# A change to a kernel

A Trainium2 kernel in raw Bass for eight cores. Each change is traced through the code before it is run; then its result is given, and at the end why.

## The inputs

From the reference program:

~~~python
kernel_name = 'mk_sandwich_d1_jaxref_1024_e43c6b'
def setup_inputs(seed: int = 0):
    np.random.seed(seed)
    _w = jnp.asarray
    def _L0_attn_setup():
        import jax, jax.numpy as jnp
        import numpy as np
        B, T, C, NH = (32, 512, 1024, 16)
        DH = C // NH
        def _rope_tables(seq_len, dim):
            inv = 1.0 / 10000.0 ** (np.arange(0, dim, 2, dtype=np.float32) / dim)
            freqs = np.arange(seq_len, dtype=np.float32)[:, None] * inv[None, :]
            return (jnp.asarray(np.cos(freqs)), jnp.asarray(np.sin(freqs)))
        def _apply_rope(x, cos, sin):
            b, t, h, d = x.shape
            d2 = d // 2
            xv = x.reshape(b, t, h, d2, 2)
            x0, x1 = (xv[..., 0], xv[..., 1])
            c = cos[None, :t, None, :]
            s = sin[None, :t, None, :]
            o0 = x0 * c - x1 * s
            o1 = x0 * s + x1 * c
            return jnp.stack([o0, o1], axis=-1).reshape(b, t, h, d)
        key = jax.random.key(seed)
        ks = jax.random.split(key, 5)
        scale = 0.02
        return {'x': jax.random.normal(ks[0], (B, T, C), dtype=jnp.float32), 'Wq': jax.random.normal(ks[1], (C, C), dtype=jnp.float32) * scale, 'Wk': jax.random.normal(ks[2], (C, C), dtype=jnp.float32) * scale, 'Wv': jax.random.normal(ks[3], (C, C), dtype=jnp.float32) * scale, 'Wo': jax.random.normal(ks[4], (C, C), dtype=jnp.float32) * scale}
    _L0_attn_in = _L0_attn_setup()
    def _L0_ffn_setup():
        import jax, jax.numpy as jnp
        import numpy as np
        B, N, D = (4, 2048, 1024)
        SPARSITY = 0.01
        key = jax.random.key(seed)
        k1, k2, k3 = jax.random.split(key, 3)
        x = jax.random.normal(k1, (B, N, D), dtype=jnp.float32)
        spatial = jax.random.normal(k2, (D, D), dtype=jnp.float32) * 0.02
        freq = jnp.fft.fft(spatial, axis=-1)
        k = int(D * SPARSITY)
        mag = jnp.abs(freq)
        kth = jax.lax.top_k(mag, k)[0][:, -1:]
        w_sparse = jnp.where(mag >= kth, freq, 0.0 + 0j)
        bias = jax.random.normal(k3, (D,), dtype=jnp.float32) * 0.01
        return {'x': x, 'w_freq_real': jnp.real(w_sparse).astype(jnp.float32), 'w_freq_imag': jnp.imag(w_sparse).astype(jnp.float32), 'bias': bias}
    _L0_ffn_in = _L0_ffn_setup()
    _d = {
        "L0_attn_x": _L0_attn_in["x"],
        "L0_attn_Wq": _L0_attn_in["Wq"],
        "L0_attn_Wk": _L0_attn_in["Wk"],
        "L0_attn_Wv": _L0_attn_in["Wv"],
        "L0_attn_Wo": _L0_attn_in["Wo"],
        "L0_ffn_w_freq_real": _L0_ffn_in["w_freq_real"],
        "L0_ffn_w_freq_imag": _L0_ffn_in["w_freq_imag"],
        "L0_ffn_bias": _L0_ffn_in["bias"],
    }
    _x0 = _d["L0_attn_x"]
    _d["L0_attn_x"] = jax.random.normal(jax.random.fold_in(jax.random.key(seed), 1), (8, 2048, 1024), dtype=_x0.dtype)
    del _x0
    return _d
~~~

## The kernel

This version passes the check below.

~~~python
import numpy as np
import ml_dtypes
import concourse.bass as bass
import concourse.mybir as mybir
from concourse.bass_utils import run_bass_kernel_spmd
from contextlib import ExitStack
F32, BF16 = mybir.dt.float32, mybir.dt.bfloat16
AF, ALU = mybir.ActivationFunctionType, mybir.AluOpType
bfd = ml_dtypes.bfloat16
T, D, NH, DH = 2048, 1024, 16, 64
NT = T // 128
NC = D // 128
QG = 512
NQG = T // QG
TCQ = QG // 128
EPS = 1e-5
NSL = 12
NB = 4
NX = 3
HS = NT // 2
def host_constants():
    i = np.arange(513)
    ang = 2.0 * np.pi * np.outer(i, np.arange(D)) / D
    edge = np.where((i == 0) | (i == 512), 0.5, 1.0)[:, None]
    C = (edge * np.cos(ang[:, 0:513]) / 32.0)
    Sn = np.sin(ang[0:512, 0:512]) / 32.0
    ct = np.ascontiguousarray(C[0:512].reshape(4, 128, 513).transpose(1, 0, 2).reshape(128, 2052).astype(bfd))
    st = np.ascontiguousarray(Sn.reshape(4, 128, 512).transpose(1, 0, 2).reshape(128, 2048).astype(bfd))
    crow = np.ascontiguousarray(C[512:513].astype(bfd))
    inv = 1.0 / 10000.0 ** (np.arange(0, DH, 2, dtype=np.float32) / DH)
    freqs = np.arange(T, dtype=np.float32)[:, None] * inv[None, :]
    cosT = np.cos(freqs); sinT = np.sin(freqs)
    cosTt = np.ascontiguousarray(cosT.reshape(NT, 128, 32).transpose(1, 0, 2).reshape(128, NT * 32))
    sgn = np.concatenate([-sinT, sinT], axis=1)
    sinTt = np.ascontiguousarray(sgn.reshape(NT, 128, 64).transpose(1, 0, 2).reshape(128, NT * 64))
    ones128 = np.ones((1, 128), dtype=bfd)
    ident = np.eye(128, dtype=bfd)
    return ct, st, crow, ident, cosTt, sinTt, ones128
def feature_order():
    p = np.arange(D)
    return np.where(p <= 512, p, 1536 - p)
def mirrored(W):
    i = np.arange(513); m = (D - i) % D
    G = np.stack([W[i][:, i].T, W[m][:, i].T, W[m][:, m].T, W[i][:, m].T])
    main = G[:, 0:512, 0:512].reshape(4, 4, 128, 4, 128).transpose(2, 3, 0, 1, 4)
    main = np.ascontiguousarray(main.reshape(128, 8192))
    dcol = np.ascontiguousarray(G[:, 0:512, 512].reshape(4, 4, 128).transpose(2, 0, 1).reshape(128, 16))
    orow = np.ascontiguousarray(G[:, 512, :].reshape(1, 2052))
    return main, dcol, orow
def perm_f_of_pos():
    p = np.arange(D); head = p // DH; r = p % DH
    return np.where(r < 32, head * DH + 2 * r, head * DH + 2 * (r - 32) + 1)
def build():
    nc = bass.Bass("TRN2", target_bir_lowering=False)
    H = lambda n, shp, dt=F32, kind="ExternalInput": nc.dram_tensor(n, shp, dt, kind=kind).ap()
    x_h = H("x", [T, D])
    wq_h = H("wqpt", [D, D]); wk_h = H("wkpt", [D, D])
    wv_h = H("wvt", [D, D]); wo_h = H("wot", [D, D])
    ct_h = H("ct", [128, 2052], BF16); st_h = H("st", [128, 2048], BF16); crow_h = H("crow", [1, 513], BF16)
    id_h = H("ident", [128, 128], BF16)
    wm_h = [H("wrm", [128, 8192]), H("wim", [128, 8192])]
    wd_h = [H("wrd", [128, 16]), H("wid", [128, 16])]
    wo1_h = [H("wro", [1, 2052]), H("wio", [1, 2052])]
    bias_h = H("biasrow", [1, D])
    cosT_h = H("cost", [128, NT * 32]); sinT_h = H("sint", [128, NT * 64])
    ones_h = H("ones128", [1, 128], BF16)
    out_h = H("out", [T, D], F32, kind="ExternalOutput")
    x_t = x_h.rearrange("(g p) c -> g p c", p=128)
    out_t = out_h.rearrange("(g p) c -> g p c", p=128)
    es = ExitStack(); E = es.enter_context
    sb = lambda n, shp, dt=BF16: E(nc.sbuf_tensor(n, shp, dt))
    U0 = sb("U0", [128, 16384])
    U1 = sb("U1", [128, 16384])
    U2 = sb("U2", [128, 24576])
    Msb = sb("Msb", [128, 8192])
    W0 = sb("W0", [128, 8192])
    W1 = sb("W1", [128, 8192])
    xs = sb("xs", [128, NB * 1024], F32)
    x1g = sb("x1g", [128, NX * 1024], F32)
    hr = sb("hr", [128, 2 * NB * 1024])
    rec = sb("rec", [128, QG], F32)
    bst = sb("bst", [128, NSL * 12], F32)
    mv = sb("mv", [128, NSL * 2], F32)
    vv = sb("vv", [128, NSL], F32)
    rstd = sb("rstd", [128, NSL], F32)
    nmr = sb("nmr", [128, NSL], F32)
    mhalf = sb("mhalf", [128, 1], F32)
    idb = sb("idb", [128, 128])
    csum = sb("csum", [128, NSL], F32)
    sum3, ngm3, sq3 = sb("sum3", [128, TCQ], F32), sb("ngm3", [128, TCQ], F32), sb("sq3", [128, TCQ], F32)
    rs3, nr3 = sb("rs3", [128, TCQ], F32), sb("nr3", [128, TCQ], F32)
    ccol = sb("ccol", [128, 16], F32)
    psA = E(nc.psum_tensor("psA", [128, 2048], F32))
    psB = E(nc.psum_tensor("psB", [128, 2048], F32))
    ps0, ps1 = psA[:, 0:1024], psA[:, 1024:2048]
    ps2, ps3 = psB[:, 0:1024], psB[:, 1024:2048]
    S = lambda n: E(nc.semaphore(n))
    d_tab, d_ones = S("d_tab"), S("d_ones")
    d_p0t, d_st, d_wedge = S("d_p0t"), S("d_st"), [S("d_wedge0"), S("d_wedge1")]
    d_wm = [S("d_wm0"), S("d_wm1")]
    d_wv = [S("d_wv0"), S("d_wv1")]
    d_wk, d_wq, d_wo, d_bias = S("d_wk"), S("d_wq"), S("d_wo"), S("d_bias")
    d_x = [S(f"d_x{i}") for i in range(NB)]
    d_id = S("d_id")
    d_xr = [S("d_xr0"), S("d_xr1")]
    d_xl = [S("d_xl0"), S("d_xl1")]
    d_rT = [S(f"d_rT{i}") for i in range(NB)]
    d_h2T = [S("d_h2T0"), S("d_h2T1")]
    d_h2L = [S(f"d_h2L{i}") for i in range(TCQ)]
    d_out = [S(f"d_out{i}") for i in range(NX)]
    t_m, t_tr, t_vp, t_kp, t_qp = S("t_m"), S("t_tr"), S("t_vp"), S("t_kp"), S("t_qp")
    t_sc, t_pv, t_op, t_ff = S("t_sc"), S("t_pv"), S("t_op"), S("t_ff")
    t_half = S("t_half")
    v_pq = S("v_pq")
    v_st, v_mv = S("v_st"), S("v_mv")
    v_hT, v_chunk = S("v_hT"), S("v_chunk")
    v_rs, v_rope = S("v_rs"), S("v_rope")
    v_rc, v_ot, v_x1, v_fin, v_last = S("v_rc"), S("v_ot"), S("v_x1"), S("v_fin"), S("v_last")
    a_m = S("a_m")
    a_h, a_vev, a_exp = S("a_h"), S("a_vev"), S("a_exp")
    a_sq, a_h2, a_y4 = S("a_sq"), S("a_h2"), S("a_y4")
    g_half, g_fold = S("g_half"), S("g_fold")
    g_m, g_const, g_qz = S("g_m"), S("g_const"), S("g_qz")
    g_var, g_rstd, g_nmr, g_h2, g_out = S("g_var"), S("g_rstd"), S("g_nmr"), S("g_h2"), S("g_out")
    g_c4, g_ngm3, g_rs3, g_nr3 = S("g_c4"), S("g_ngm3"), S("g_rs3"), S("g_nr3")
    hs, rop = hr[:, 0:4096], hr[:, 4096:8192]
    early = x1g[:].bitcast(BF16)
    cosb, sinb = early[:, 0:512], early[:, 512:1536]
    rsc = rec[:].bitcast(BF16)
    qz, biasb, onesb = hr[:, 0:2048], hr[0:1, 2048:3072], hr[0:1, 3072:3200]
    h2s, h2T = hr[:, 4096:6144], hr[:, 6144:8192]
    Wm = [xs[:, 0:2048], xs[:, 2048:4096]]
    tabC, tabS = early[:, 1536:6144], W0[:, 4096:8192]
    Ct, Crow = tabC[:, 0:2052], tabC[0:1, 2056:2569]
    St = tabS[:, 0:2048]
    F_v = [Msb[:, 2048 * i:2048 * i + 2048] for i in range(4)]
    X_v = [W1[:, 2048 * i:2048 * i + 2048] for i in range(4)]
    Fo = [tabC[0:1, 3096:3609], tabC[0:1, 3612:4124]]
    Fd_v = [tabC[:, 4128:4132], tabC[:, 4132:4136]]
    X_c = {0: tabC[:, 4136:4140], 3: tabC[:, 4140:4144]}
    X1e, X2e = tabS[0:1, 3080:3593], tabC[0:1, 2576:3088]
    Wd = [hr[:, 3200:3232].bitcast(F32), hr[:, 3232:3264].bitcast(F32)]
    Wo1 = xs[0:1, 0:2052]
    q_set = [hr[:, 4096:8192].bitcast(F32), xs[:, 0:2048]]
    quarter = lambda nb, k: q_set[nb % 2][:, 512 * k:512 * k + 512] if k < 4 else x1g[:, 0:512]
    edge_q = [quarter(0, 0)[0:1], quarter(0, 1)[0:1]]
    psG = [psB[:, 1024:1536], psB[:, 1536:2048]]
    SIZES = [5, 4, 4, 5] * 4 + [3, 5, 4] + [5, 4, 5, 4] * 4 + [3, 5, 5]
    FIRST = [sum(SIZES[:k]) for k in range(len(SIZES) + 1)]
    NPA, NPIECE = 19, len(SIZES)
    M_START = 4
    def units_by(i):
        return max(0, min(FIRST[-1], 20 * (i - M_START + 1) // 13))
    slot = lambda t, i, n: t[:, 1024 * (i % n):1024 * (i % n) + 1024]
    ps_of = lambda g: (ps0, ps1, ps2, ps3)[g % 4]
    psh_of = lambda g: ps0[:, 512 * (g % 2):512 * (g % 2) + 512].bitcast(BF16)
    psv_of = lambda g: (ps3, ps1, ps2)[g % 3]
    Vp = U2[:].rearrange("p (g c w j) -> p g c w j", c=NC, w=3, j=64)
    PT = xs[:].bitcast(BF16)[:, 4096:8192]
    pss_of = lambda i: (ps0, ps1)[i % 2]
    pv_of = lambda h: (ps2[:, 0:512], ps2[:, 512:1024])[h % 2]
    OT = [W0[:, 0:4096], W0[:, 4096:8192]]
    LASTQ = NQG - 1
    N14 = NT - 2
    late = U1[:].bitcast(F32)
    x1l = lambda n: slot(x1g, n, NX) if n < NT - 1 else late[:, 0:1024]
    h2s_of = lambda n: slot(h2s, n, 2) if n < N14 else U1[:, 4096 + 1024 * (n - N14):5120 + 1024 * (n - N14)]
    h2T_of = lambda n: slot(h2T, n, 2) if n < N14 else U1[:, 6144 + 1024 * (n - N14):7168 + 1024 * (n - N14)]
    xr_of = lambda n: slot(xs, n, 2) if n < N14 else slot(xs, n, NB)
    squares = U1[:, 2048:3072]
    sl3 = lambda t, tc: t[:, tc:tc + 1]
    y4_of = lambda tc: late[:, 4096 + 1024 * tc:5120 + 1024 * tc]
    ps_tail = lambda qg, tc: ps3 if qg < LASTQ else (ps0, ps1, ps2, ps3)[tc]
    def ln_of(which, n):
        qg, tc = n // TCQ, n % TCQ
        if qg < LASTQ:
            k = {2: (0, 2, 5, 8), 3: (1, 3, 6, 9), 4: (4, 7, 10, 11)}[which][tc]
        else:
            k = {2: (0, 1, 2, 3), 4: (4, 5, 6, 7)}[which][tc]
        return NT + 12 * qg + k
    sl1 = lambda t, n: t[:, n % NSL:n % NSL + 1]
    blk = E(nc.Block())
    @blk.sync
    def _(e):
        def xload1(g):
            if g >= NB:
                e.wait_ge(a_h, g - NB + 1)
            e.dma_start(out=slot(xs, g, NB), in_=x_t[g]).then_inc(d_x[g % NB], 16)
        def to_rT(r, U, g):
            e.wait_ge(v_rope, r + 1)
            e.dma_start(out=U[:].rearrange("p (c t) -> p c t", t=T)[:, :, 128 * g:128 * g + 128],
                        in_=slot(rop, r, NB).rearrange("p (c j) -> p c j", j=128),
                        transpose=True).then_inc(d_rT[r % NB], 16)
        for g in range(NT):
            xload1(g)
            if g == 0:
                e.dma_start(out=idb[:], in_=id_h[:]).then_inc(d_id, 16)
        for g in range(NT):
            to_rT(g, U1, g)
        def xload2(n):
            if n >= 2:
                e.wait_ge(v_x1, n - 1)
            e.dma_start(out=slot(xs, n, 2), in_=x_t[n]).then_inc(d_xr[n % 2], 16)
        for g in range(NT):
            if g == NT - 1:
                e.wait_ge(t_qp, NT)
                e.dma_start(out=St, in_=st_h[:]).then_inc(d_st, 16)
            to_rT(NT + g, U0, g)
        e.wait_ge(g_m, 16)
        xload2(0); xload2(1)
        def to_h2T(n):
            e.wait_ge(g_h2, n + 1)
            if n >= 2:
                e.wait_ge(t_ff, n - 1)
            e.dma_start(out=h2T_of(n).rearrange("p (c t) -> p c t", t=128),
                        in_=h2s_of(n).rearrange("p (c j) -> p c j", j=128),
                        transpose=True).then_inc(d_h2T[n % 2], 16)
            if n + 2 < N14:
                xload2(n + 2)
        def store(n):
            e.wait_ge(g_out, n + 1)
            e.dma_start(out=out_t[n], in_=x1l(n)).then_inc(d_out[n % NX], 16)
        for qg in range(LASTQ):
            n = TCQ * qg
            to_h2T(n); to_h2T(n + 1)
            store(n)
            to_h2T(n + 2)
            store(n + 1)
            to_h2T(n + 3)
            store(n + 2); store(n + 3)
        n = TCQ * LASTQ
        e.wait_ge(t_pv, NQG * NH * HS)
        for i in range(2):
            e.dma_start(out=xr_of(N14 + i), in_=x_t[N14 + i]).then_inc(d_xl[i], 16)
        for tc in range(TCQ):
            e.wait_ge(a_h2, tc + 1)
            e.dma_start(out=h2T_of(n + tc).rearrange("p (c t) -> p c t", t=128),
                        in_=h2s_of(n + tc).rearrange("p (c j) -> p c j", j=128),
                        transpose=True).then_inc(d_h2L[tc], 16)
        for tc in range(TCQ):
            e.wait_ge(v_last, tc + 1)
            e.dma_start(out=out_t[n + tc], in_=x1l(n + tc)).then_inc(d_out[(n + tc) % NX], 16)
        for i in range(NX):
            e.wait_ge(d_out[i], 16 * ((NT - 1 - i) // NX + 1))
    @blk.gpsimd
    def _(e):
        def wload(dst, src, sem):
            e.dma_start(out=dst.rearrange("p (r c) -> p r c", c=1024),
                        in_=src.rearrange("(r p) c -> p r c", p=128)).then_inc(sem, 16)
        e.memset(mhalf[:], -0.5).then_inc(g_const, 1)
        for k in range(2):
            e.dma_start(out=W0[:].rearrange("p (r c) -> p r c", c=1024)[:, :, 512 * k:512 * k + 512],
                        in_=wv_h.rearrange("(r p) c -> p r c", p=128)[:, :, 512 * k:512 * k + 512]).then_inc(d_wv[k], 16)
        def ln_scale(n):
            e.wait_ge(v_mv, n + 1)
            if n == 0:
                e.wait_ge(g_const, 1)
            m = mv[:, 2 * (n % NSL):2 * (n % NSL) + 2]
            e.tensor_scalar(sl1(vv, n), m[:, 1:2], EPS, None, ALU.add).then_inc(g_var, 1)
            e.wait_ge(g_var, n + 1)
            e.tensor_tensor(sl1(rstd, n), sl1(vv, n), mhalf[:], ALU.pow).then_inc(g_rstd, 1)
            e.wait_ge(g_rstd, n + 1)
            e.tensor_scalar(sl1(nmr, n), m[:, 0:1], sl1(rstd, n), -1.0, ALU.mult, ALU.mult).then_inc(g_nmr, 1)
        for g in range(NT):
            ln_scale(g)
            e.memset(Vp[:, g, :, 1, :], 1.0).then_inc(g_const, 1)
            if g == 7:
                wload(W1[:], wk_h, d_wk)
                e.dma_start(out=cosb[:], in_=cosT_h[:]).then_inc(d_tab, 16)
                e.dma_start(out=sinb[:], in_=sinT_h[:]).then_inc(d_tab, 16)
        def edge_fold(w):
            op = (ALU.add, ALU.subtract)[w]
            e.wait_ge(d_wedge[w], (48, 16)[w])
            if w == 0:
                e.tensor_tensor(Wd[0][:, 0:8], Wd[0][:, 0:8], Wd[0][:, 8:16], ALU.add)
                e.tensor_tensor(Wd[1][:, 0:8], Wd[1][:, 0:8], Wd[1][:, 8:16], ALU.subtract)
            e.tensor_tensor(Wo1[:, 0:1026], Wo1[:, 0:1026], Wo1[:, 1026:2052], op).then_inc(g_half, 1)
            e.wait_ge(g_half, w + 1)
            if w == 0:
                e.tensor_tensor(Fd_v[0], Wd[0][:, 0:4], Wd[0][:, 4:8], ALU.add).then_inc(g_fold, 1)
                e.tensor_tensor(Fd_v[1], Wd[1][:, 0:4], Wd[1][:, 4:8], ALU.add).then_inc(g_fold, 1)
                e.tensor_tensor(Fo[0], Wo1[:, 0:513], Wo1[:, 513:1026], ALU.add).then_inc(g_fold, 1)
            else:
                e.tensor_tensor(Fo[1][:, 0:512], Wo1[:, 0:512], Wo1[:, 513:1025], ALU.subtract).then_inc(g_fold, 1)
        def fold(b):
            db, w, blk_w = b // 2, b % 2, Wm[b % 2]
            e.wait_ge(d_wm[w], 16 * (db + 1))
            e.tensor_tensor(blk_w[:, 0:1024], blk_w[:, 0:1024], blk_w[:, 1024:2048],
                            (ALU.add, ALU.subtract)[w]).then_inc(g_half, 1)
            e.wait_ge(g_half, 3 + b)
            for i, op in (((0, ALU.add), (2, ALU.subtract)), ((1, ALU.add), (3, ALU.subtract)))[w]:
                e.tensor_tensor(F_v[i].rearrange("p (k d) -> p k d", d=512)[:, :, 128 * db:128 * db + 128],
                                blk_w[:, 0:512].rearrange("p (k d) -> p k d", d=128),
                                blk_w[:, 512:1024].rearrange("p (k d) -> p k d", d=128), op).then_inc(g_fold, 1)
        def q_half(hc):
            qg, h = hc // NH, hc % NH
            r0 = 64 * (h % 2)
            if h == 0:
                for i in range(NB):
                    e.wait_ge(d_rT[i], 16 * (NB + qg + 1))
            if hc >= NB:
                e.wait_ge(t_sc, HS * (hc - NB + 1))
            e.tensor_copy(qz[r0:r0 + 64, QG * (hc % NB):QG * (hc % NB) + QG],
                          U0[r0:r0 + 64, T * (h // 2) + QG * qg:T * (h // 2) + QG * qg + QG]).then_inc(g_qz, 1)
            e.wait_ge(g_qz, hc + 1)
        def after_oproj(n):
            qg, tc = n // TCQ, n % TCQ
            ln_scale(ln_of(2, n))
            m = ln_of(3, n)
            ln_scale(m)
            e.wait_ge(g_nmr, m + 1)
            if n == 0:
                e.wait_ge(t_m, NPIECE)
            if n >= 2:
                e.wait_ge(d_h2T[n % 2], 16 * (n // 2))
            e.tensor_scalar(h2s_of(n), x1l(n), sl1(rstd, m), sl1(nmr, m),
                            ALU.mult, ALU.add).then_inc(g_h2, 1)
            e.wait_ge(g_h2, n + 1)
        def after_ffn(n):
            qg, tc = n // TCQ, n % TCQ
            m = ln_of(4, n)
            ln_scale(m)
            e.wait_ge(g_nmr, m + 1)
            e.wait_ge(v_fin, n + 1)
            e.tensor_scalar(x1l(n), x1l(n), sl1(nmr, ln_of(2, n)), sl1(nmr, m),
                            ALU.add, ALU.add).then_inc(g_out, 1)
            e.wait_ge(g_out, n + 1)
        e.wait_ge(t_tr, NT)
        e.wait_ge(g_nmr, NT)
        e.wait_ge(g_const, NT + 1)
        for i in range(NB):
            zero = 64 * (1 - i % 2)
            e.memset(qz[zero:zero + 64, QG * i:QG * i + QG], 0.0).then_inc(g_const, 1)
            e.wait_ge(g_const, NT + i + 2)
        e.dma_start(out=onesb, in_=ones_h[:]).then_inc(d_ones, 16)
        e.dma_start(out=biasb, in_=bias_h[:]).then_inc(d_bias, 16)
        e.wait_ge(t_vp, NT)
        wload(W0[:], wq_h, d_wq)
        edge_fold(0)
        edge_fold(1)
        for b in range(8):
            fold(b)
        def m_rows(nb):
            r, q, t, p = quarter(nb, 0), quarter(nb, 1), quarter(nb, 3), quarter(nb, 4)
            up, dn = 1024 * nb, 1024 * (4 + nb)
            e.wait_ge(v_pq, 4 * nb + 4)
            e.tensor_tensor(Msb[:, up:up + 512], p, q, ALU.add).then_inc(g_m, 1)
            e.tensor_tensor(Msb[:, up + 513:up + 1024], p[:, 1:512], q[:, 1:512], ALU.subtract).then_inc(g_m, 1)
            e.tensor_tensor(Msb[:, dn:dn + 512], r, t, ALU.subtract).then_inc(g_m, 1)
            e.tensor_tensor(Msb[:, dn + 513:dn + 1024], r[:, 1:512], t[:, 1:512], ALU.add).then_inc(g_m, 1)
            e.wait_ge(g_m, 4 * nb + 4)
        def m_edges():
            mcol = Msb[:].rearrange("p (r c) -> p r c", c=1024)
            pa, pd = [ccol[:, 4 * k:4 * k + 4].rearrange("p (r c) -> p r c", c=1) for k in range(2)]
            e.wait_ge(a_m, NPIECE)
            e.tensor_tensor(mcol[:, 0:4, 512:513], pa, pd, ALU.add).then_inc(g_m, 1)
            e.tensor_tensor(mcol[:, 4:8, 512:513], pa, pd, ALU.subtract).then_inc(g_m, 1)
            e.wait_ge(g_m, 18)
            ae, be = edge_q
            e.tensor_tensor(Msb[0:1, 4096:4608], ae, be, ALU.subtract).then_inc(g_m, 1)
            e.tensor_tensor(Msb[0:1, 4609:5120], ae[:, 1:512], be[:, 1:512], ALU.add).then_inc(g_m, 1)
            e.tensor_copy(Msb[0:1, 4608:4609], ccol[0:1, 8:9]).then_inc(g_m, 1)
            e.wait_ge(g_m, 21)
            e.wait_ge(t_m, NPIECE)
            wload(W1[:], wo_h, d_wo)
        q_half(0); q_half(1); q_half(2)
        for qg in range(NQG):
            n = TCQ * (qg - 1)
            for h in range(NH):
                if NH * qg + h + 3 < NH * NQG:
                    q_half(NH * qg + h + 3)
                if qg == 0:
                    if h in (8, 10, 11, 12):
                        m_rows((8, 10, 11, 12).index(h))
                    elif h == 13:
                        m_edges()
                if qg > 0:
                    if h == 1:
                        after_oproj(n)
                    elif h == 3:
                        after_oproj(n + 1)
                    elif h == 5:
                        after_ffn(n)
                    elif h == 7:
                        after_oproj(n + 2)
                    elif h == 9:
                        after_ffn(n + 1)
                    elif h == 11:
                        after_oproj(n + 3)
                    elif h == 13:
                        after_ffn(n + 2)
                    elif h == 15:
                        after_ffn(n + 3)
        def last_shift(n):
            e.wait_ge(g_nmr, ln_of(4, n) + 1)
            e.tensor_tensor(sl1(csum, n), sl1(nmr, ln_of(2, n)), sl1(nmr, ln_of(4, n)), ALU.add).then_inc(g_c4, 1)
        n = TCQ * LASTQ
        def last_mean3(tc):
            e.wait_ge(v_x1, n + tc + 1)
            e.tensor_scalar(sl3(ngm3, tc), sl3(sum3, tc), -1.0 / D, None, ALU.mult).then_inc(g_ngm3, 1)
        def last_scale3(tc):
            e.wait_ge(a_sq, tc + 1)
            e.tensor_scalar(sl3(sq3, tc), sl3(sq3, tc), 1.0 / D, EPS, ALU.mult, ALU.add).then_inc(g_rs3, 1)
            e.wait_ge(g_rs3, 2 * tc + 1)
            e.tensor_tensor(sl3(rs3, tc), sl3(sq3, tc), mhalf[:], ALU.pow).then_inc(g_rs3, 1)
            e.wait_ge(g_rs3, 2 * tc + 2)
            e.wait_ge(g_ngm3, tc + 1)
            e.tensor_tensor(sl3(nr3, tc), sl3(ngm3, tc), sl3(rs3, tc), ALU.mult).then_inc(g_nr3, 1)
        ln_scale(ln_of(2, n))
        last_mean3(0)
        ln_scale(ln_of(2, n + 1))
        last_scale3(0)
        last_mean3(1)
        ln_scale(ln_of(2, n + 2))
        last_scale3(1)
        last_mean3(2)
        ln_scale(ln_of(2, n + 3))
        last_scale3(2)
        last_mean3(3)
        last_scale3(3)
        for tc in range(TCQ):
            ln_scale(ln_of(4, n + tc))
            last_shift(n + tc)
    @blk.tensor
    def _(e):
        def product_part(ps, i, b, m, stage, j):
            stat, mov, last_stat, last_mov, col = stage
            last = last_mov(i)
            rows = 128 if m == 128 else 1
            if j < 4:
                return e.matmul(ps[0:rows, 0:512], stat(i, b, m)(j), mov(i, j), start=(j == 0),
                                stop=(j == 3 and last is None))
            return e.matmul(ps[0:rows, 0:512], last_stat(i, b, m), last[:, 0:512], start=False, stop=True)
        def product_column(out, i, b, m, stage):
            stat, mov, last_stat, last_mov, col = stage
            last = last_mov(i)
            for j in range(4):
                ins = e.matmul(out, stat(i, b, m)(j), col(i, j), start=(j == 0), stop=(j == 3 and last is None))
            if last is not None:
                ins = e.matmul(out, last_stat(i, b, m), last[:, 512:513], start=False, stop=True)
            return ins
        ctc = lambda kc: Ct[:, 513 * kc:513 * kc + 512]
        stc = lambda kc: St[:, 512 * kc:512 * kc + 512]
        def statA(i, b, m):
            if m == 1:
                return lambda kc: Fd_v[i][:, kc:kc + 1]
            return lambda kc: F_v[i][:, 512 * kc + 128 * b:512 * kc + 128 * b + 128]
        def last_statA(i, b, m):
            f = Fo[0] if i == 0 else Fo[1]
            return f[:, 512:513] if m == 1 else f[:, 128 * b:128 * b + 128]
        movA = lambda i, kc: ctc(kc) if i in (0, 3) else stc(kc)
        colA = lambda i, kc: Ct[:, 513 * kc + 512:513 * kc + 513]
        last_movA = lambda i: Crow if i in (0, 3) else None
        def statB(i, b, m):
            if m == 1:
                return lambda kc: Ct[:, 513 * kc + 512:513 * kc + 513]
            if i < 2:
                return lambda kc: Ct[:, 513 * kc + 128 * b:513 * kc + 128 * b + 128]
            return lambda kc: St[:, 512 * kc + 128 * b:512 * kc + 128 * b + 128]
        def last_statB(i, b, m):
            return Crow[:, 512:513] if m == 1 else Crow[:, 128 * b:128 * b + 128]
        movB = lambda i, kc: X_v[i][:, 512 * kc:512 * kc + 512]
        colB = lambda i, kc: X_c[i][:, kc:kc + 1]
        last_movB = lambda i: (X1e, X2e)[i] if i < 2 else None
        A = (statA, movA, last_statA, last_movA, colA)
        B = (statB, movB, last_statB, last_movB, colB)
        def m_part(u):
            k = sum(1 for f in FIRST[1:] if f <= u)
            j, ps = u - FIRST[k], psG[k % 2]
            if j == 0:
                if k >= 2:
                    e.wait_ge(a_m, k - 1)
                if k == 1:
                    e.wait_ge(d_st, 16)
                if k == 0:
                    e.wait_ge(d_p0t, 32)
                    e.wait_ge(v_rope, 2 * NT)
                if k < 16 and k % 4 == 0:
                    e.wait_ge(g_fold, 4 + 4 * (k // 4 + 1))
                if k == NPA:
                    e.wait_ge(a_m, NPA)
            if k < 16:
                ins = product_part(ps, k % 4, k // 4, 128, A, j)
            elif k == 16:
                if j > 0:
                    return
                for db in range(4):
                    product_column(ps[:, db:db + 1], 0, db, 128, A)
                    product_column(ps[:, 4 + db:5 + db], 3, db, 128, A)
                product_column(ps[0:1, 8:9], 0, 4, 1, A).then_inc(t_m, 1)
                return
            elif k < NPA:
                ins = product_part(ps, k - 17, 4, 1, A, j)
            elif k < NPA + 16:
                ins = product_part(ps, (0, 3, 1, 2)[(k - NPA) % 4], (k - NPA) // 4, 128, B, j)
            elif k == NPA + 16:
                if j > 0:
                    return
                for nb in range(4):
                    product_column(ps[:, nb:nb + 1], 0, nb, 128, B)
                    product_column(ps[:, 4 + nb:5 + nb], 3, nb, 128, B)
                product_column(ps[0:1, 8:9], 0, 4, 1, B).then_inc(t_m, 1)
                return
            else:
                ins = product_part(ps, k - NPA - 17, 4, 1, B, j)
            if j == SIZES[k] - 1:
                ins.then_inc(t_m, 1)
        def proj_half(ps, g, W, ng):
            for kc in range(NC):
                ins = e.matmul(ps[:, 512 * ng:512 * ng + 512],
                               U0[:, T * kc + 128 * g:T * kc + 128 * g + 128],
                               W[:, 1024 * kc + 512 * ng:1024 * kc + 512 * ng + 512],
                               start=(kc == 0), stop=(kc == NC - 1))
            return ins
        def proj(ps, g, W):
            proj_half(ps, g, W, 0)
            return proj_half(ps, g, W, 1)
        def to_hT(g):
            e.wait_ge(a_h, g + 1)
            if g == 0:
                e.wait_ge(d_id, 16)
            if g >= 2:
                e.wait_ge(v_hT, g - 1)
            for c in range(NC):
                ins = e.transpose(psh_of(g)[:, 128 * c:128 * c + 128],
                                  slot(hs, g, NB)[:, 128 * c:128 * c + 128], idb[:])
            ins.then_inc(t_tr, 1)
        to_hT(0); to_hT(1)
        for ng in range(2):
            e.wait_ge(d_wv[ng], 16)
            for g in range(3):
                if ng == 0:
                    e.wait_ge(v_hT, g + 1)
                    if g < 2:
                        to_hT(g + 2)
                ins = proj_half(psv_of(g), g, W0, ng)
                if ng == 1:
                    ins.then_inc(t_vp, 1)
        for g in range(3, NT):
            if g + 1 < NT:
                to_hT(g + 1)
            e.wait_ge(v_hT, g + 1)
            e.wait_ge(a_vev, g - 2)
            proj(psv_of(g), g, W0).then_inc(t_vp, 1)
        e.wait_ge(d_wk, 16)
        for g in range(NT):
            if 1 <= g < 4:
                e.wait_ge(a_vev, NT - 3 + g)
            elif g >= 4:
                e.wait_ge(v_rope, g - 3)
            proj(ps_of(g), g, W1).then_inc(t_kp, 1)
        e.wait_ge(d_wq, 16)
        for g in range(NT):
            e.wait_ge(v_rope, NT + g - 3)
            proj(ps_of(g), g, W0).then_inc(t_qp, 1)
        NI = NQG * NH * HS
        def scores(i):
            hc, j = i // HS, i % HS
            h = hc % NH
            if j == 0:
                e.wait_ge(g_qz, hc + 1)
                if hc == 0:
                    e.wait_ge(g_const, NT + NB + 1)
            if i < 2:
                if i == 0:
                    for k in range(NB):
                        e.wait_ge(d_rT[k], 16 * (NT // NB))
                e.wait_ge(v_rope, NT + 13 + i)
            else:
                e.wait_ge(a_exp, i - 1)
            ps = pss_of(i)
            for k in range(2):
                kt = 2 * j + k
                ins = e.matmul(ps[:, 512 * k:512 * k + 512],
                               U1[:, T * (h // 2) + 128 * kt:T * (h // 2) + 128 * kt + 128],
                               qz[:, QG * (hc % NB):QG * (hc % NB) + QG], start=True, stop=True)
            ins.then_inc(t_sc, 1)
        def values(i):
            hc, j = i // HS, i % HS
            h = hc % NH
            pv = pv_of(hc)
            if j == 0:
                if hc >= 2:
                    e.wait_ge(v_ot, hc - 1)
                elif hc == 0:
                    e.wait_ge(a_vev, NT)
                    e.wait_ge(v_rope, NT + 15)
            e.wait_ge(a_exp, i + 1)
            for k in range(2):
                kt = 2 * j + k
                o = 1536 * kt + 192 * (h // 2) + 64 * (h % 2)
                ins = e.matmul(pv, U2[:, o:o + 128], PT[:, 1024 * (i % NB) + 512 * k:1024 * (i % NB) + 512 * k + 512],
                               start=(kt == 0), stop=(kt == NT - 1))
            ins.then_inc(t_pv, 1)
        def oproj_part(n, m):
            qg, tc = n // TCQ, n % TCQ
            ps, ng, kc = ps_tail(qg, tc), m // NC, m % NC
            if m == 0:
                if tc == 0:
                    e.wait_ge(v_ot, NH * (qg + 1))
                    if qg == 0:
                        e.wait_ge(d_wo, 16)
                        e.wait_ge(v_rope, 2 * NT)
                if tc == 0 and qg > 0:
                    e.wait_ge(v_fin, n)
                elif tc == 1:
                    e.wait_ge(v_x1, n)
                elif tc >= 2:
                    e.wait_ge(v_fin, n - 1)
            ins = e.matmul(ps[:, 512 * ng:512 * ng + 512],
                           OT[qg % 2][:, QG * kc + 128 * tc:QG * kc + 128 * tc + 128],
                           W1[:, 1024 * kc + 512 * ng:1024 * kc + 512 * ng + 512],
                           start=(kc == 0), stop=(kc == NC - 1))
            if m == 15:
                ins.then_inc(t_op, 1)
        def ffn_part(n, m):
            qg, tc = n // TCQ, n % TCQ
            ps, ng, kc = ps_tail(qg, tc), m // (NC + 1), m % (NC + 1)
            if m == 0:
                if qg < LASTQ:
                    e.wait_ge(d_h2T[n % 2], 16 * (n // 2 + 1))
                else:
                    e.wait_ge(d_h2L[tc], 16)
                if n == 0:
                    e.wait_ge(d_bias, 16)
                    e.wait_ge(d_ones, 16)
                    e.wait_ge(g_m, 21)
                if tc == 3 and qg < LASTQ:
                    e.wait_ge(v_fin, n)
                elif qg < LASTQ:
                    e.wait_ge(v_x1, n + 2)
                else:
                    e.wait_ge(v_x1, n + 1)
            half = ps[:, 512 * ng:512 * ng + 512]
            if kc < NC:
                ins = e.matmul(half, h2T_of(n)[:, 128 * kc:128 * kc + 128],
                               Msb[:, 1024 * kc + 512 * ng:1024 * kc + 512 * ng + 512],
                               start=(kc == 0), stop=False)
            else:
                ins = e.matmul(half, onesb, biasb[0:1, 512 * ng:512 * ng + 512],
                               start=False, stop=True)
            if m == 17:
                ins.then_inc(t_ff, 1)
            elif m == NC and qg == LASTQ:
                ins.then_inc(t_half, 1)
        def behind(s):
            phase, u = (s - 136) // 16, (s - 136) % 16
            if s < 128:
                for m in range(units_by(s - 1), units_by(s)):
                    m_part(m)
            if s < 136 or u >= 12:
                return
            n = TCQ * (phase // 8) + (0, 1, 0, 2, 1, 3, 2, 3)[phase % 8]
            if phase % 8 in (0, 1, 3, 5):
                for m in range(16 * u // 12, 16 * (u + 1) // 12):
                    oproj_part(n, m)
            else:
                per = 12 if n < TCQ * LASTQ - 1 else 6
                for m in range(18 * min(u, per) // per, 18 * min(u + 1, per) // per):
                    ffn_part(n, m)
        def last_oproj(tc, ms):
            n, ps = TCQ * LASTQ + tc, ps_tail(LASTQ, tc)
            for m in ms:
                ng, kc = m // NC, m % NC
                if m == 0:
                    e.wait_ge(v_ot, NH * NQG - 1)
                    if tc < 2:
                        e.wait_ge(a_exp, NI - 1 + tc)
                    elif tc == 3:
                        e.wait_ge(v_fin, TCQ * LASTQ)
                if kc == NC - 1:
                    e.wait_ge(v_chunk, tc + 1)
                if tc == 2 and m == NC:
                    e.wait_ge(v_chunk, TCQ)
                ins = e.matmul(ps[:, 512 * ng:512 * ng + 512],
                               OT[LASTQ % 2][:, QG * kc + 128 * tc:QG * kc + 128 * tc + 128],
                               W1[:, 1024 * kc + 512 * ng:1024 * kc + 512 * ng + 512],
                               start=(kc == 0), stop=(kc == NC - 1))
            if ms[-1] == 15:
                ins.then_inc(t_op, 1)
        scores(0); scores(1)
        for i in range(NI):
            if i + 2 < NI:
                scores(i + 2)
            if i == NI - 1:
                last_oproj(0, range(0, 5))
            values(i)
            behind(i)
        n = TCQ * LASTQ
        last_oproj(0, (5, 6, 8, 9, 10, 11, 12, 13, 14, 7, 15))
        for tc in range(1, TCQ):
            last_oproj(tc, range(16))
        for tc in range(TCQ):
            for m in range(18):
                ffn_part(n + tc, m)
    @blk.vector
    def _(e):
        def ln_stats(n, src, halves=((None, 0), (None, 0))):
            b = bst[:, 12 * (n % NSL):12 * (n % NSL) + 12]
            if n >= NSL:
                e.wait_ge(g_nmr, n - NSL + 1)
            if halves[0][0] is not None:
                e.wait_ge(*halves[0])
            e.bn_stats(b[:, 0:6], src[:, 0:512])
            if halves[1][0] is not None:
                e.wait_ge(*halves[1])
            e.bn_stats(b[:, 6:12], src[:, 512:1024]).then_inc(v_st, 1)
            e.wait_ge(v_st, n + 1)
            e.bn_aggr(mv[:, 2 * (n % NSL):2 * (n % NSL) + 2], b).then_inc(v_mv, 1)
        def ln_hoist(g):
            e.wait_ge(d_x[g % NB], 16 * (g // NB + 1))
            ln_stats(g, slot(xs, g, NB))
        def rope(r, ps_view, out_tile, g, done):
            ct = cosb[:, 32 * g:32 * g + 32].rearrange("p (a b) -> p a b", a=1).to_broadcast((128, 32, 32))
            st = sinb[:, 64 * g:64 * g + 64].rearrange("p (a two b) -> p a two b", a=1, two=2)
            x3 = ps_view.rearrange("p (h j) -> p h j", j=32)
            o3 = out_tile.rearrange("p (h j) -> p h j", j=32)
            x4 = ps_view.rearrange("p (h two j) -> p h two j", two=2, j=32)
            s4 = rsc.rearrange("p (h two j) -> p h two j", two=2, j=32)
            e.tensor_tensor(o3, x3, ct, ALU.mult)
            e.tensor_tensor(s4, x4[:, :, ::-1, :], st.to_broadcast((128, 16, 2, 32)), ALU.mult).then_inc(v_rs, 1)
            e.wait_ge(v_rs, r + 1)
            e.tensor_tensor(out_tile, out_tile, rsc, ALU.add).then_inc(done, 1)
        def rope_of(r, ps, g):
            if r >= NB:
                e.wait_ge(d_rT[r % NB], 16 * (r // NB))
            if r >= 1:
                e.wait_ge(v_rope, r)
            rope(r, ps, slot(rop, r, NB), g, v_rope)
        def hT_out(g):
            e.wait_ge(t_tr, g + 1)
            e.tensor_copy(U0[:].rearrange("p (c t) -> p c t", t=T)[:, :, 128 * g:128 * g + 128],
                          psh_of(g).rearrange("p (c t) -> p c t", t=128)).then_inc(v_hT, 1)
        ln_hoist(0); ln_hoist(1)
        for g in range(NT):
            hT_out(g)
            if g + 2 < NT:
                ln_hoist(g + 2)
        e.wait_ge(d_tab, 32)
        for g in range(NT):
            e.wait_ge(t_kp, g + 1)
            rope_of(g, ps_of(g), g)
        for g in range(NT):
            e.wait_ge(t_qp, g + 1)
            rope_of(NT + g, ps_of(g), g)
        def m_quarters(nb):
            a, d, b, c, p = [quarter(nb, k) for k in range(5)]
            e.wait_ge(a_m, NPA + 4 * nb + 4)
            if nb >= 1:
                e.wait_ge(g_m, 4 * nb)
            e.tensor_tensor(p, a, d, ALU.add)
            e.tensor_tensor(a, a, d, ALU.subtract).then_inc(v_pq, 2)
            e.wait_ge(v_pq, 4 * nb + 2)
            e.tensor_tensor(d, c, b, ALU.subtract)
            e.tensor_tensor(c, c, b, ALU.add).then_inc(v_pq, 2)
        def normalize(hc):
            qg, h = hc // NH, hc % NH
            pv = pv_of(hc)
            o, l = 64 * (h % 2), 64 * (1 - h % 2)
            e.wait_ge(t_pv, HS * (hc + 1))
            if qg >= 2 and h == 0:
                e.wait_ge(t_op, TCQ * (qg - 1))
            elif qg == 1 and h == 0:
                e.wait_ge(t_m, NPIECE)
            e.reciprocal(rec[o:o + 64, :], pv[l:l + 64, :]).then_inc(v_rc, 1)
            e.wait_ge(v_rc, hc + 1)
            e.tensor_tensor(OT[qg % 2][o:o + 64, QG * (h // 2):QG * (h // 2) + QG], pv[o:o + 64, :],
                            rec[o:o + 64, :], ALU.mult).then_inc(v_ot, 1)
        def after_oproj(n):
            qg, tc = n // TCQ, n % TCQ
            m = ln_of(2, n)
            e.wait_ge(t_op, n + 1)
            ln_stats(m, ps_tail(qg, tc))
            e.wait_ge(d_xr[n % 2], 16 * (n // 2 + 1))
            if n >= NX:
                e.wait_ge(d_out[n % NX], 16 * (n // NX))
            else:
                e.wait_ge(g_m, 21)
            e.wait_ge(g_rstd, m + 1)
            e.scalar_tensor_tensor(x1l(n), ps_tail(qg, tc), sl1(rstd, m), xr_of(n),
                                   ALU.mult, ALU.add).then_inc(v_x1, 1)
            e.wait_ge(v_x1, n + 1)
            ln_stats(ln_of(3, n), x1l(n))
        def after_ffn(n):
            qg, tc = n // TCQ, n % TCQ
            m = ln_of(4, n)
            e.wait_ge(t_ff, n + 1)
            ln_stats(m, ps_tail(qg, tc))
            e.wait_ge(g_rstd, m + 1)
            e.wait_ge(g_h2, n + 1)
            e.scalar_tensor_tensor(x1l(n), ps_tail(qg, tc), sl1(rstd, m), x1l(n),
                                   ALU.mult, ALU.add).then_inc(v_fin, 1)
        def normalize_last(tc):
            hc, c = NH * NQG - 1, 128 * tc
            pv = pv_of(hc)
            if tc == 0:
                e.wait_ge(t_pv, HS * (hc + 1))
            e.reciprocal(rec[64:128, c:c + 128], pv[0:64, c:c + 128]).then_inc(v_rc, 1)
            e.wait_ge(v_rc, hc + 1 + tc)
            e.tensor_tensor(OT[LASTQ % 2][64:128, QG * (NH // 2 - 1) + c:QG * (NH // 2 - 1) + c + 128],
                            pv[64:128, c:c + 128], rec[64:128, c:c + 128], ALU.mult).then_inc(v_chunk, 1)
        for qg in range(NQG):
            n = TCQ * (qg - 1)
            for h in range(NH):
                if qg < LASTQ or h < NH - 1:
                    normalize(NH * qg + h)
                if qg == 0:
                    if h in (8, 10, 11, 12):
                        m_quarters((8, 10, 11, 12).index(h))
                if qg > 0:
                    if h == 1:
                        after_oproj(n)
                    elif h == 3:
                        after_oproj(n + 1)
                    elif h == 5:
                        after_ffn(n)
                    elif h == 7:
                        after_oproj(n + 2)
                    elif h == 9:
                        after_ffn(n + 1)
                    elif h == 11:
                        after_oproj(n + 3)
                    elif h == 13:
                        after_ffn(n + 2)
                    elif h == 15:
                        after_ffn(n + 3)
        n = TCQ * LASTQ
        def last_stats2(tc):
            e.wait_ge(t_op, n + tc + 1)
            ln_stats(ln_of(2, n + tc), ps_tail(LASTQ, tc))
        def last_residual(tc):
            m = ln_of(2, n + tc)
            if tc < 2:
                e.wait_ge(d_xr[tc], 16 * (NT // 2 - 1))
            else:
                e.wait_ge(d_xl[tc - 2], 16)
            if tc < 3:
                e.wait_ge(d_out[(n + tc) % NX], 16 * ((n + tc) // NX))
            e.wait_ge(g_rstd, m + 1)
            e.scalar_tensor_tensor(x1l(n + tc), ps_tail(LASTQ, tc), sl1(rstd, m), xr_of(n + tc),
                                   ALU.mult, ALU.add, accum_out=sl3(sum3, tc)).then_inc(v_x1, 1)
        def last_stats4(tc):
            ln_stats(ln_of(4, n + tc), ps_tail(LASTQ, tc), halves=((t_half, tc + 1), (t_ff, n + tc + 1)))
        def last_sum(tc):
            e.wait_ge(a_y4, tc + 1)
            e.tensor_tensor(x1l(n + tc), x1l(n + tc), y4_of(tc), ALU.add).then_inc(v_last, 1)
        normalize_last(0); normalize_last(1)
        last_stats2(0)
        normalize_last(2)
        last_residual(0)
        last_stats2(1)
        normalize_last(3)
        last_residual(1)
        last_stats2(2)
        last_residual(2)
        last_stats2(3)
        last_residual(3)
        last_stats4(0); last_stats4(1)
        last_sum(0)
        last_stats4(2)
        last_sum(1)
        last_stats4(3)
        last_sum(2); last_sum(3)
    @blk.scalar
    def _(e):
        def h_apply(g):
            e.wait_ge(g_nmr, g + 1)
            if g >= NB:
                e.wait_ge(t_tr, g - NB + 1)
            e.activation(slot(hs, g, NB), slot(xs, g, NB), AF.Identity, bias=sl1(nmr, g),
                         scale=sl1(rstd, g)).then_inc(a_h, 1)
        e.wait_ge(g_const, 1)
        e.activation(ccol[:, 15:16], mhalf[:], AF.Exp)
        for g in range(3):
            h_apply(g)
        for g in range(NT):
            if g + 3 < NT:
                h_apply(g + 3)
            e.wait_ge(t_vp, g + 1)
            e.copy(Vp[:, g, :, 0:3:2, :], psv_of(g).rearrange("p (c w j) -> p c w j", w=2, j=64)).then_inc(a_vev, 1)
        e.dma_start(out=Ct, in_=ct_h[:]).then_inc(d_p0t, 16)
        e.dma_start(out=Crow, in_=crow_h[:]).then_inc(d_p0t, 16)
        e.wait_ge(t_tr, NT)
        e.dma_start(out=Wd[0], in_=wd_h[0][:]).then_inc(d_wedge[0], 16)
        e.dma_start(out=Wd[1], in_=wd_h[1][:]).then_inc(d_wedge[0], 16)
        e.wait_ge(a_h, NT)
        e.dma_start(out=Wo1, in_=wo1_h[0][:]).then_inc(d_wedge[0], 16)
        e.wait_ge(g_fold, 3)
        e.dma_start(out=Wo1, in_=wo1_h[1][:]).then_inc(d_wedge[1], 16)
        for b in range(8):
            e.wait_ge(g_fold, 4 if b < 2 else 4 + 2 * (b - 1))
            e.wait_ge(v_rope, 3 * b + 2)
            e.dma_start(out=Wm[b % 2], in_=wm_h[b % 2][:, 2048 * (b // 2):2048 * (b // 2) + 2048]).then_inc(d_wm[b % 2], 16)
        def m_out(k):
            ps = psG[k % 2]
            e.wait_ge(t_m, k + 1)
            if k < 16:
                e.copy(X_v[k % 4][:, 512 * (k // 4):512 * (k // 4) + 512], ps).then_inc(a_m, 1)
            elif k == 16:
                e.copy(tabC[:, 4136:4144], ps[:, 0:8])
                e.copy(X1e[:, 512:513], ps[0:1, 8:9]).then_inc(a_m, 1)
            elif k < NPA:
                e.copy((X1e[:, 0:512], X2e)[k - 17], ps[0:1, :]).then_inc(a_m, 1)
            elif k < NPA + 16:
                nb, j = (k - NPA) // 4, (k - NPA) % 4
                if nb == 0 and j == 0:
                    for q in range(NB):
                        e.wait_ge(d_rT[q], 16 * (2 * NT // NB))
                if nb >= 2 and j == 0:
                    e.wait_ge(g_m, 4 * (nb - 1))
                e.copy(quarter(nb, j), ps).then_inc(a_m, 1)
            elif k == NPA + 16:
                e.copy(ccol[:, 0:8], ps[:, 0:8])
                e.copy(ccol[0:1, 8:9], ps[0:1, 8:9]).then_inc(a_m, 1)
            else:
                e.wait_ge(g_m, 12)
                e.copy(edge_q[k - NPA - 17], ps[0:1, :]).then_inc(a_m, 1)
        for i in range(NQG * NH * HS):
            e.wait_ge(t_sc, i + 1)
            if i == 0:
                e.wait_ge(g_fold, 20)
            if i >= NB:
                e.wait_ge(t_pv, i - NB + 1)
            e.activation(slot(PT, i, NB), pss_of(i), AF.Exp, scale=0.125).then_inc(a_exp, 1)
            for k in range(NPIECE):
                if units_by(i - 3) < FIRST[k + 1] <= units_by(i - 2):
                    m_out(k)
        n = TCQ * LASTQ
        for tc in range(TCQ):
            e.wait_ge(g_ngm3, tc + 1)
            if tc >= 1:
                e.wait_ge(a_sq, tc)
            e.activation(squares, x1l(n + tc), AF.Square, bias=sl3(ngm3, tc),
                         accum_out=sl3(sq3, tc)).then_inc(a_sq, 1)
            e.wait_ge(g_nr3, tc + 1)
            if tc < 2:
                e.wait_ge(d_h2T[tc], 16 * (NT // 2 - 2))
            e.activation(h2s_of(n + tc), x1l(n + tc), AF.Identity, bias=sl3(nr3, tc),
                         scale=sl3(rs3, tc)).then_inc(a_h2, 1)
        for tc in range(TCQ):
            e.wait_ge(g_c4, tc + 1)
            e.activation(y4_of(tc), ps_tail(LASTQ, tc), AF.Identity, bias=sl1(csum, n + tc),
                         scale=sl1(rstd, ln_of(4, n + tc))).then_inc(a_y4, 1)
    es.close()
    return nc
def make_inmaps(ins):
    ct, st, crow, ident, cosTt, sinTt, ones128 = host_constants()
    f = perm_f_of_pos()
    phi = feature_order()
    wrm, wrd, wro = mirrored(ins["L0_ffn_w_freq_real"])
    wim, wid, wio = mirrored(ins["L0_ffn_w_freq_imag"])
    base = dict(
        wqpt=np.ascontiguousarray(ins["L0_attn_Wq"][f].T[phi]),
        wkpt=np.ascontiguousarray(ins["L0_attn_Wk"][f].T[phi]),
        wvt=np.ascontiguousarray(ins["L0_attn_Wv"].T[phi]),
        wot=np.ascontiguousarray(ins["L0_attn_Wo"].T[:, phi]),
        ct=ct, st=st, crow=crow, ident=ident, wrm=wrm, wim=wim, wrd=wrd, wid=wid, wro=wro, wio=wio,
        biasrow=np.ascontiguousarray(ins["L0_ffn_bias"][phi].reshape(1, D)),
        cost=cosTt, sint=sinTt, ones128=ones128)
    x = ins["L0_attn_x"]
    return [dict(base, x=np.ascontiguousarray(x[b][:, phi])) for b in range(x.shape[0])]
_CACHE = {}
def kernel(L0_attn_x, L0_attn_Wq, L0_attn_Wk, L0_attn_Wv, L0_attn_Wo,
           L0_ffn_w_freq_real, L0_ffn_w_freq_imag, L0_ffn_bias):
    ins = dict(L0_attn_x=np.asarray(L0_attn_x), L0_attn_Wq=np.asarray(L0_attn_Wq),
               L0_attn_Wk=np.asarray(L0_attn_Wk), L0_attn_Wv=np.asarray(L0_attn_Wv),
               L0_attn_Wo=np.asarray(L0_attn_Wo),
               L0_ffn_w_freq_real=np.asarray(L0_ffn_w_freq_real),
               L0_ffn_w_freq_imag=np.asarray(L0_ffn_w_freq_imag),
               L0_ffn_bias=np.asarray(L0_ffn_bias))
    if "nc" not in _CACHE:
        _CACHE["nc"] = build()
    nc = _CACHE["nc"]
    in_maps = make_inmaps(ins)
    res = run_bass_kernel_spmd(nc, in_maps, core_ids=list(range(8)))
    out = np.stack([np.asarray(r["out"]) for r in res.results], axis=0)
    return np.ascontiguousarray(out[:, :, feature_order()]).astype(np.float32)
~~~

## The check

Each version is built for the chip and then run in the instruction-level simulator with its race detector on. The run must end, and the outputs must be finite and agree with the reference within bounds. A version can fail by a data race, a semaphore race, a deadlock, NaN or inf, wrong values, a read of memory that it has not written, or a refusal by the build. The simulator fills memory that was never written with NaN and refuses most reads of bytes that still belong to an earlier tile.

## Change 1, to the kernel above

~~~diff
--- before.py
+++ after.py
@@ -129,7 +129,7 @@
     rsc = rec[:].bitcast(BF16)
     qz, biasb, onesb = hr[:, 0:2048], hr[0:1, 2048:3072], hr[0:1, 3072:3200]
     h2s, h2T = hr[:, 4096:6144], hr[:, 6144:8192]
-    Wm = [xs[:, 0:2048], xs[:, 2048:4096]]
+    wm_of = lambda b: xs[:, 0:2048] if b % 2 == 0 else xs[:, 2048:4096] if b < 4 else hr[:, 4096:8192].bitcast(F32)
     tabC, tabS = early[:, 1536:6144], W0[:, 4096:8192]
     Ct, Crow = tabC[:, 0:2052], tabC[0:1, 2056:2569]
     St = tabS[:, 0:2048]
@@ -206,6 +206,11 @@
                 e.wait_ge(t_qp, NT)
                 e.dma_start(out=St, in_=st_h[:]).then_inc(d_st, 16)
             to_rT(NT + g, U0, g)
+        for i in range(NB):
+            e.wait_ge(d_rT[i], 16 * (2 * NT // NB))
+        for b in range(5, 8):
+            e.wait_ge(g_fold, 4 + 2 * (4 if b == 5 else b - 1))
+            e.dma_start(out=wm_of(b), in_=wm_h[b % 2][:, 2048 * (b // 2):2048 * (b // 2) + 2048]).then_inc(d_wm[b % 2], 16)
         e.wait_ge(g_m, 16)
         xload2(0); xload2(1)
         def to_h2T(n):
@@ -283,7 +288,7 @@
             else:
                 e.tensor_tensor(Fo[1][:, 0:512], Wo1[:, 0:512], Wo1[:, 513:1025], ALU.subtract).then_inc(g_fold, 1)
         def fold(b):
-            db, w, blk_w = b // 2, b % 2, Wm[b % 2]
+            db, w, blk_w = b // 2, b % 2, wm_of(b)
             e.wait_ge(d_wm[w], 16 * (db + 1))
             e.tensor_tensor(blk_w[:, 0:1024], blk_w[:, 0:1024], blk_w[:, 1024:2048],
                             (ALU.add, ALU.subtract)[w]).then_inc(g_half, 1)
@@ -292,6 +297,7 @@
                 e.tensor_tensor(F_v[i].rearrange("p (k d) -> p k d", d=512)[:, :, 128 * db:128 * db + 128],
                                 blk_w[:, 0:512].rearrange("p (k d) -> p k d", d=128),
                                 blk_w[:, 512:1024].rearrange("p (k d) -> p k d", d=128), op).then_inc(g_fold, 1)
+            e.wait_ge(g_fold, 4 + 2 * (b + 1))
         def q_half(hc):
             qg, h = hc // NH, hc % NH
             r0 = 64 * (h % 2)
@@ -338,7 +344,7 @@
         wload(W0[:], wq_h, d_wq)
         edge_fold(0)
         edge_fold(1)
-        for b in range(8):
+        for b in range(4):
             fold(b)
         def m_rows(nb):
             r, q, t, p = quarter(nb, 0), quarter(nb, 1), quarter(nb, 3), quarter(nb, 4)
@@ -370,7 +376,9 @@
                 if NH * qg + h + 3 < NH * NQG:
                     q_half(NH * qg + h + 3)
                 if qg == 0:
-                    if h in (8, 10, 11, 12):
+                    if h < 4:
+                        fold(4 + h)
+                    elif h in (8, 10, 11, 12):
                         m_rows((8, 10, 11, 12).index(h))
                     elif h == 13:
                         m_edges()
@@ -887,10 +895,10 @@
         e.dma_start(out=Wo1, in_=wo1_h[0][:]).then_inc(d_wedge[0], 16)
         e.wait_ge(g_fold, 3)
         e.dma_start(out=Wo1, in_=wo1_h[1][:]).then_inc(d_wedge[1], 16)
-        for b in range(8):
+        for b in range(5):
             e.wait_ge(g_fold, 4 if b < 2 else 4 + 2 * (b - 1))
             e.wait_ge(v_rope, 3 * b + 2)
-            e.dma_start(out=Wm[b % 2], in_=wm_h[b % 2][:, 2048 * (b // 2):2048 * (b // 2) + 2048]).then_inc(d_wm[b % 2], 16)
+            e.dma_start(out=wm_of(b), in_=wm_h[b % 2][:, 2048 * (b // 2):2048 * (b // 2) + 2048]).then_inc(d_wm[b % 2], 16)
         def m_out(k):
             ps = psG[k % 2]
             e.wait_ge(t_m, k + 1)
@@ -918,7 +926,7 @@
         for i in range(NQG * NH * HS):
             e.wait_ge(t_sc, i + 1)
             if i == 0:
-                e.wait_ge(g_fold, 20)
+                e.wait_ge(g_fold, 12)
             if i >= NB:
                 e.wait_ge(t_pv, i - NB + 1)
             e.activation(slot(PT, i, NB), pss_of(i), AF.Exp, scale=0.125).then_inc(a_exp, 1)
~~~

### Trace

1. The diff in order.
 - `Wm` becomes `wm_of(b)`: even b gives `xs[:, 0:2048]`; b = 1, 3 give `xs[:, 2048:4096]`; b = 5, 7 give `hr[:, 4096:8192]` as F32.
 - The sync queue gains waits on the four `d_rT`, then loads of blocks 5, 6, 7 that increment `d_wm[b % 2]`, each behind a `g_fold` wait.
 - `fold` reads `wm_of(b)` and ends with a wait on `g_fold`.
 - GpSimd folds 0 to 3 up front, and `fold(4 + h)` inside the head loop for h = 0 to 3, qg = 0.
 - The scalar queue loads blocks 0 to 4 only.
 - The first exp waits for `g_fold` 12 in place of 20.

2. Values of `g_fold`. `edge_fold(0)` gives 3 and `edge_fold(1)` gives 1, so 4. Each fold adds 2: 6, 8, 10, 12 after folds 0 to 3, then 14, 16, 18, 20. The new wait `4 + 2 * (b + 1)` is 6 for b = 0 and 20 for b = 7. It names exactly the fold's own last increment, so it can be met. `g_half` stays at 3 + b after fold b's first operation, since the two edge folds give 2.

3. Does exp overwrite a block still being folded? `PT` is bf16 4096:8192 of `xs`, which is F32 columns 2048:4096. Blocks 1 and 3 lived there, and `g_fold` 12 can be reached only after both output operations of fold 3. Blocks 4 and 6 lie in columns 0:2048, outside `PT`. Blocks 5 and 7 lie in `hr`. The lowered threshold fits the new placement. `Wo1` reaches to column 2052, but its last reader is inside the first four counts.

4. Is the `hr` half free when block 5 lands? It is `rop`, written by rope and read by the transposing DMAs. Sync waits `d_rT[i]` for 16 * 32 / 4 = 128, and each of the four semaphores gets eight transposes of 16, so 128 is every one of them. The Trainium skill warns that completion is not FIFO per issuing engine; here the full counts are waited on. Each transpose was issued behind `v_rope`, so the Vector writes are ordered too. `qz`, `biasb`, `onesb` and `Wd` end at bf16 column 3264, below 4096.

5. Who writes that half afterwards? `quarter(0, j)` for j < 4 is the same memory. `m_out(19)` writes it after `t_m` 20. Tensor passes piece 12 only after `g_fold` = 4 + 4 * 4 = 20, hence after fold 7. Pieces 19 onward follow on the same queue, and the scalar copy follows `t_m`. `q_set[1]`, over `xs[:, 0:2048]`, comes later still. `h2s` and `h2T` come behind `t_m` at `NPIECE`. These accesses are ordered.

6. Loads against earlier folds.
 - Block 4, scalar: waits 4 + 2 * 3 = 10, so fold 2 has left `xs[:, 0:2048]`.
 - Block 5, sync: waits 4 + 2 * 4 = 12.
 - Block 6: waits 14, so fold 4 has left `xs[:, 0:2048]`.
 - Block 7: waits 16, so fold 5 has left the `hr` half.
 Each threshold covers the last user of its buffer, in-place writes included.

7. `d_wm` now has increments from two queues; can one wait be met by a different DMA? `d_wm[0]`: blocks 0, 2, 4 from scalar, 6 from sync. Block 6 is issued after fold 4, which itself waited for 48, so block 4 had fully landed. `d_wm[1]`: block 5 is issued after fold 3, which waited for 32; block 7 after fold 5, which waited for 48. No two DMAs of one semaphore are in flight together, which is what the Trainium skill's warning about partial increments asks for.

8. Deadlock in the head loop. At h = 0 GpSimd runs `q_half(3)`, with no `t_sc` wait because hc < 4, then fold 4, whose load sits in the scalar queue before the exp loop and needs only `g_fold` 10 and `v_rope` 14. At h = 1, `q_half(4)` waits `t_sc` 8, then fold 5. At h = 2, `t_sc` 16, fold 6. At h = 3, `t_sc` 24, fold 7.

9. Tensor's side of the same loop. `FIRST[8]` = 36 and `FIRST[12]` = 54. `units_by(27)` = 480 // 13 = 36 and `units_by(28)` = 38, so unit 36, which waits `g_fold` 16, is in `behind(28)`; by then scores 30 are issued. Unit 54 waits 20: `units_by(38)` = 53 and `units_by(39)` = 55, so it is in `behind(39)`, with scores 41 issued. GpSimd needs only 24 scores for fold 7. Scores 32 wait `g_qz` 5, which comes after fold 4; scores 40, issued at trip 38, wait `g_qz` 6, after fold 5. Neither fold waits for those scores. Scores 48 need `q_half(6)`, after fold 6, which waits for 16 scores. No cycle appears. Earlier, units 0 and 18 wait for 8 and 12, which the first four folds supply.

10. Sync's added waits come after all its Q transposes and the `St` load, and before `g_m` 16. Nothing needed by folds 4 to 7 or by scores lies behind them in that queue. `xload2(0)` still waits for `g_m` 16, reached after `m_rows(3)`, so its write to `xs[:, 0:2048]` comes after block 6 and `q_set[1]` are used.

11. A new overlap: the first exp used to wait for all folds, so no fold ran beside Tensor pieces. Now folds 4 to 7 write `F_v` in `Msb` while Tensor reads it. Is a byte shared? Fold 4 has db = 2 and writes columns 256:384 of each 512 in `F_v[0]` and `F_v[2]`. Pieces 0 to 7 read `512 * kc + 128 * b` with b = 0, 1, that is columns 0:256 of each 512. Piece 8 reads column block 2 only after count 16, and piece 12 block 3 only after 20. The ranges interleave but are disjoint. The passing code already has such interleaving unordered at g = 15: the GpSimd memset of `Vp[:, g, :, 1, :]` beside the scalar copy into `Vp[:, g, :, 0:3:2, :]`.

12. What else leaned on exp's old count of 20? `X_v` in `W1` is written after `t_m`, which follows the K projections on Tensor. `OT[0]` in `W0` columns 0:4096 follows the Q projections. `m_rows` overwrites `Msb` only after `v_pq`, which follows `a_m` 23, long after the stage-A reads. None relied on it alone.

13. Operands: the F32 view is 2048 wide, matching the DMA source of 2048 columns. Both fold inputs and the outputs span 128 partitions in SBUF, legal for GpSimd. The plain DMAs from sync neither cast nor transpose. Block b keeps source columns `2048 * (b // 2)`, so the values are unchanged. No space is added.

14. No fault was found. The riskiest access is block 5's DMA into the `rop` half of `hr`, closed by `e.wait_ge(d_rT[i], 16 * (2 * NT // NB))`; next is the concurrent writing of `F_v`, closed by disjoint columns and piece waits 16 and 20. The forecast is a pass.

Verdict before the run: it passes the check (chance of passing: 90 in 100).

### Result

The version passed the check.

## Why change 1 passed

A near version failed with a data race:

~~~text
RaceCondition: Serialization hazard (Pool instruction with Q7 core 4 reading SBUF partitions 64-79 then Pool instruction with Q7 core 0 reading SBUF partitions 64-79): the earlier instruction is Pool instruction #112 and engine Pool is only synchronized with Pool instructions through #110 when the current instruction issues; two Q7 cores both reading, or both writing, the same 16 SBUF partitions at the same time can corrupt data and hang the Pool engine (seen on trn2 hardware). Make the Pool engine wait for the earlier instruction's completion before it issues the current one.
Earlier instruction:
[cut]
~~~

From that version to this one:

~~~diff
--- before.py
+++ after.py
@@ -298,4 +298,5 @@
                                 blk_w[:, 0:512].rearrange("p (k d) -> p k d", d=128),
                                 blk_w[:, 512:1024].rearrange("p (k d) -> p k d", d=128), op).then_inc(g_fold, 1)
+            e.wait_ge(g_fold, 4 + 2 * (b + 1))
         def q_half(hc):
             qg, h = hc // NH, hc % NH
~~~

The easiest place to break is the Pool queue, where the change puts `fold(4 + h)` between `q_half` copies. `fold` starts at partition 0, so Q7 core 4 reads partitions 64 to 79. An odd head's copy reads `U0[r0:r0 + 64, ...]` with `r0 = 64`, and cores are counted from that start, so core 0 reads the same partitions. The message gives the rule: two cores must not both read, or both write, the same 16 partitions at once.

At h = 1 the order is `q_half(4)`, `fold(5)`; at h = 2 comes `q_half(5)`, with `r0 = 64`. `e.wait_ge(g_fold, 4 + 2 * (b + 1))` makes Pool wait for 16 before that copy, and for 20 between `fold(7)` and `q_half(7)`.

The near version lacks only this line. Its message has #112 unfinished and Pool synchronized through #110, which fits two output operations left after the `g_half` wait. The pair is likely `fold(5)` and `q_half(5)`; the printout is cut.

In the earlier kernel all folds came before `q_half(0)`, which also starts at partition 0 and ends in a `g_qz` wait, so the first copy at 64 came after a completion wait.

On a chip. No chip run of this version is shown, and a pass in the simulator leaves that open.

The trace in hindsight. The forecast was right. Its reasons settle the rest of the change: steps 4 to 6 order the loads into the new buffer, step 7 the shared semaphores, steps 8 and 9 the progress. Two sentences are too broad, without harm to the forecast. Step 6 says that each threshold covers the last user of its buffer, but for block 5 it is the `d_rT` waits of step 4 that do so, and its `g_fold` threshold of 12 serves `d_wm[1]`. Step 10 says that nothing needed by folds 4 to 7 lies behind the added waits, but the loads of blocks 5 to 7 do. The omission is in step 2, which says of the new wait only that it "can be met", and step 8, which sets `q_half` beside the folds without comparing start partitions 0 and 64; step 14 names another access as riskiest. The pass settles, for the simulator only, the doubt about deadlock and about `F_v` written beside Tensor's reads.

To carry over. When Pool instructions are moved between others, compare the start partitions of neighbours: where they differ and two cores would both read, or both write, the same 16 partitions, find the completion wait or an explicit drain between them.
